# A change to a kernel

A Trainium2 kernel in Tile. Each change is traced through the code before it is run; then its result is given, and at the end why.

## The inputs

The reference program's inputs, by name, type and shape:

~~~text
x: float32 [12500, 256]
src: int32 [212500]
dst: int32 [212500]
edge_type_8: int32 [212500]
edge_weight: float32 [212500]
L0_gnn_weight: float32 [8, 8192]
L0_ffn_attention_mask: float32 [8, 1, 1, 512]
L0_ffn_wr: float32 [256, 1]
L0_ffn_br: float32 [1]
L0_ffn_w1: float32 [256, 1024]
L0_ffn_b1: float32 [1024]
L0_ffn_w2: float32 [1024, 256]
L0_ffn_b2: float32 [256]
L1_gnn_W: float32 [256, 256]
L1_gnn_att_src: float32 [4, 64]
L1_gnn_att_dst: float32 [4, 64]
L1_gnn_bias: float32 [256]
L1_ffn_Wg: float32 [256, 8]
L1_ffn_bg: float32 [8]
L1_ffn_W1: float32 [8, 256, 512]
L1_ffn_b1: float32 [8, 512]
L1_ffn_W2: float32 [8, 512, 256]
L1_ffn_b2: float32 [8, 256]
~~~

## The kernel

This version passes the check below. Parts that the changes do not touch are left out, as marked.

~~~python
import heapq
from contextlib import ExitStack, nullcontext
import concourse.bass as bass
import concourse.tile as tile
from concourse import mybir
from concourse._compat import with_exitstack
F32 = mybir.dt.float32
BF16 = mybir.dt.bfloat16
I32 = mybir.dt.int32
AF = mybir.ActivationFunctionType
OP = mybir.AluOpType
AX = mybir.AxisListType
# ... lines 13 to 16 left out
PSUM = bass.MemoryType.PSUM
P = 128
EPS = 1e-5
BIG = 1.0e38
LOWEST = -3.0e38
# ... lines 22 to 24 left out
WIN = 96
HALO = 64
BIN = 512
GS = 30
SUB = 6
class Plan:
    def __init__(self):
        self.todo, self.n, self.now = [], 0, -1
    def put(self, step, work):
        heapq.heappush(self.todo, (max(step, self.now), self.n, work))
        self.n += 1
    def follow(self, step, work):
        def part():
            wait = next(work, None)
            if wait is not None:
                self.put(self.now + wait, part)
        self.put(step, part)
    def queue(self, line, step, work):
        def parts():
            yield from work
            line.pop(0)
            if line:
                self.follow(self.now + 1, line[0])
        line.append(parts())
        if len(line) == 1:
            self.follow(step, line[0])
    def run(self):
        while self.todo:
            self.now, _, work = heapq.heappop(self.todo)
            work()
def count_before(nc, wk, psr, flags, before, ones, NM):
    pw = psr.tile([P, NM], F32, name="cb_w")
    nc.tensor.matmul(pw, before, flags, start=True, stop=True)
    pt = psr.tile([P, NM], F32, name="cb_t")
    nc.tensor.matmul(pt, ones, flags, start=True, stop=True)
    tot = wk.tile([P, NM], F32, name="cb_tot")
    nc.vector.tensor_copy(tot, pt)
    run = wk.tile([P, NM], F32, name="cb_run")
    nc.vector.tensor_tensor_scan(run, tot, tot, 0.0, op0=OP.add, op1=OP.max)
    nc.vector.tensor_tensor(run, run, tot, op=OP.subtract)
    nc.vector.tensor_tensor(run, run, pw, op=OP.add)
    return run
@with_exitstack
def gnn_ffn_kernel(ctx: ExitStack, tc: tile.TileContext, x, src, dst, etype, eweight, w_rel, wr, br,
                   fw1, fb1, fw2, fb2, W, att_src, att_dst, bias, Wg, bg, W1, b1, W2, b2, out):
    nc = tc.nc
    N, D = x.shape
# ... lines 72 to 77 left out
    NE, _, EH = W1.shape
    assert D == 256 and H * CH == D and SB * NB == D
    NM = -(-N // P)
    TAIL = N - (NM - 1) * P
    NK = -(-(N + 1) // P)
    C = -(-E // (P * P))
# ... lines 84 to 90 left out
    TOPK = max(1, N // 2)
    TOPK = TOPK - 1 if TOPK > 1 else 1
# ... lines 93 to 95 left out
        return bass.AP(tensor=ap1d.tensor, offset=ap1d.offset, ap=[[0, P], [1, n]])
    const = ctx.enter_context(tc.tile_pool(name="const", bufs=1))
    dram = ctx.enter_context(tc.tile_pool(name="dram", bufs=1, space=DRAM))
    T0 = dram.tile([N * R, D], F32, name="T0")
# ... lines 100 to 106 left out
    T1A = dram.tile([N, D + H], F32, name="T1A")
# ... lines 108 to 110 left out
    NT = -(-E // P)
    NGR = -(-NT // GS)
# ... lines 113 to 119 left out
    nc.gpsimd.iota(jp, pattern=[[1, P]], base=0, channel_multiplier=-1)
    col = const.tile([P, P], F32, name="col")
    nc.gpsimd.iota(col, pattern=[[1, P]], base=0, channel_multiplier=0,
                   allow_small_or_imprecise_dtypes=True)
    ident = const.tile([P, P], F32, name="ident")
    nc.vector.tensor_scalar(ident, jp, 0.0, None, op0=OP.is_equal)
    before = const.tile([P, P], F32, name="before")
    nc.vector.tensor_scalar(before, jp, 0.0, None, op0=OP.is_gt)
    after = const.tile([P, P], F32, name="after")
    nc.vector.tensor_scalar(after, jp, 0.0, None, op0=OP.is_lt)
# ... lines 130 to 133 left out
    ones = const.tile([P, P], F32, name="ones")
    nc.vector.memset(ones, 1.0)
    node = const.tile([P, NM], F32, name="node")
    nc.gpsimd.iota(node, pattern=[[P, NM]], base=0, channel_multiplier=1,
                   allow_small_or_imprecise_dtypes=True)
# ... lines 139 to 149 left out
        G = mv.shape[1]
# ... lines 151 to 177 left out
    def gather(o, table, idx):
        return nc.gpsimd.indirect_dma_start(out=o, out_offset=None, in_=table,
                                            in_offset=bass.IndirectOffsetOnAxis(ap=idx, axis=0))
# ... lines 181 to 197 left out
                key = wk.tile([P, 1], F32, name="key")
# ... lines 199 to 237 left out
    SRCC = dram.tile([P, P * C], I32, name="SRCC")
    ROWC = dram.tile([P, P * C], I32, name="ROWC")
    EWC = dram.tile([P, P * C], F32, name="EWC")
    LCC = dram.tile([P, P * C], F32, name="LCC")
# ... lines 242 to 273 left out
        nc.vector.scalar_tensor_tensor(rowF, srcF, float(R), typR, op0=OP.mult, op1=OP.add)
# ... lines 275 to 279 left out
        nc.vector.tensor_reduce(falls, fall, axis=AX.X, op=OP.add)
# ... lines 281 to 307 left out
        for i, (t, nat, around, dt) in enumerate(((NS, KSN, 0.0, F32), (NBR, NBN, -FAR, F32), (DM, DMN, 0.0, BF16))):
# ... lines 309 to 314 left out
        nc.gpsimd.iota(step, pattern=[[241, C]], base=704, channel_multiplier=241 * C)
# ... lines 316 to 319 left out
        lc = pp.tile([P, LR], F32, name="lc")
# ... lines 321 to 323 left out
        nc.vector.tensor_scalar(fall, lc, 0.0, 0.0, op0=OP.is_lt, op1=OP.add, accum_out=viol[:, 0:1])
        nc.vector.tensor_scalar(fall, lc, WIN - 0.5, 0.0, op0=OP.is_gt, op1=OP.add, accum_out=viol[:, 1:2])
        later = pp.tile([P, LR], F32, name="later")
        nc.sync.dma_start(later, bass.AP(tensor=DSTT.tensor, offset=DSTT.offset + HALO, ap=[[LR, P], [1, LR]]))
        nc.vector.tensor_tensor(later, later, dstF, op=OP.is_equal)
        nc.vector.scalar_tensor_tensor(fall, dstF, float(N), later, op0=OP.is_lt, op1=OP.mult,
                                       accum_out=viol[:, 2:3])
# ... lines 331 to 334 left out
        nc.vector.tensor_reduce(total, viol, axis=AX.X, op=OP.add)
# ... lines 336 to 339 left out
        rowC = pp.tile([P, P * C], I32, name="rowC")
        srcC = pp.tile([P, P * C], I32, name="srcC")
        ewC = pp.tile([P, P * C], F32, name="ewC")
        lcC = pp.tile([P, P * C], F32, name="lcC")
# ... lines 344 to 355 left out
    with ExitStack() as ta:
        wp = ta.enter_context(tc.tile_pool(name="ta_w", bufs=1))
        xp_ = ta.enter_context(tc.tile_pool(name="ta_x", bufs=3))
        sm = ta.enter_context(tc.tile_pool(name="ta_s", bufs=3))
        tb_ = ta.enter_context(tc.tile_pool(name="ta_t", bufs=3))
        pst = ta.enter_context(tc.tile_pool(name="ta_pt", bufs=2, space=PSUM))
# ... lines 362 to 369 left out
        for ms in GROUPS:
# ... lines 371 to 375 left out
            for i, m in enumerate(ms):
                xn = xp_.tile([P, D], F32, name="xn")
                normalized(xn, xg[:, i, :], mv[:, i, :])
                pt = pst.tile([P, 2, P], F32, name="pt")
                for k in range(2):
                    transpose(pt[:, k, :], xn[:, k * P:(k + 1) * P])
                xT = xp_.tile([P, 2, P], F32, name="xT")
                evac(xT, pt)
                tb = tb_.tile([P, R, 2, P], F32, name="tb")
                for k in range(2):
                    for r4 in range(0, R, 4):
                        pm = psm.tile([P, 4, P], F32, name="pm")
                        nc.tensor.matmul(pm, xT[:, k, :], BD[:, k, r4:r4 + 4, :], start=True, stop=True)
                        evac(tb[:, r4:r4 + 4, k, :], pm)
                nc.sync.dma_start(T0n[m * P:m * P + rows(m), :],
                                  tb[:rows(m)].rearrange("p r k o -> p (r k o)"))
    KH = FH // P
# ... lines 393 to 399 stand in the diff
        brB = wp.tile([P, 1], F32, name="brB")
        nc.sync.dma_start(brB, bcast(br, 1))
        w1s = wp.tile([P, 2, FH], F32, name="w1s")
        nc.sync.dma_start(w1s, fw1.rearrange("(k p) h -> p k h", p=P))
        w2s = wp.tile([P, KH, D], F32, name="w2s")
        nc.sync.dma_start(w2s, fw2.rearrange("(k p) d -> p k d", p=P))
        b2B = wp.tile([P, D], F32, name="b2B")
        nc.sync.dma_start(b2B, bcast(fb2, D))
        b1s = wp.tile([P, KH], F32, name="b1s")
        Wa = wp.tile([P, 2, D + 2 * H], F32, name="Wa")
        nc.sync.dma_start(Wa[:, :, :D], W.rearrange("(k p) d -> p k d", p=P))
        with ExitStack() as su:
# ... lines 412 to 425 left out
            for k in range(2):
# ... lines 427 to 429 left out
                for i in range(2):
                    pb = pss.tile([P, P], F32, name="pb")
                    transpose(pb, Wa[:, i, k * P:(k + 1) * P])
                    nc.vector.tensor_copy(WT_[:, k, i * P:(i + 1) * P], pb)
            for i in range(2):
                pb = pss.tile([P, P], F32, name="pb")
                for k in range(2):
# ... lines 437 to 443 stand in the diff
            yield 1
            xn = wk.tile([P, D], F32, name="xn")
            normalized(xn, X[:, m, :], MV[:, m, :])
            junk = wk.tile([P, D], F32, name="junk")
            nc.vector.scalar_tensor_tensor(junk, xn, 1.0, wrB, op0=OP.mult, op1=OP.mult,
                                           accum_out=WT[:, m:m + 1])
# ... lines 450 to 511 stand in the diff
            wk = ff.enter_context(tc.tile_pool(name="ff_w", bufs=2))
            pst = ff.enter_context(tc.tile_pool(name="ff_pt", bufs=2, space=PSUM))
            psh = ff.enter_context(tc.tile_pool(name="ff_ph", bufs=3, space=PSUM))
            psy = ff.enter_context(tc.tile_pool(name="ff_py", bufs=3, space=PSUM))
            for ms in GROUPS:
                G = len(ms)
                xT = wk.tile([P, 2, 4 * P], F32, name="xT")
                for i, m in enumerate(ms):
                    xn = wk.tile([P, D], F32, name="xn")
                    normalized(xn, X[:, m, :], MV[:, m, :])
                    pt = pst.tile([P, 2, P], F32, name="pt")
# ... lines 523 to 528 left out
                    ph = psh.tile([P, 4 * P], F32, name="ph")
# ... lines 530 to 535 left out
                    py = psy.tile([P, D], F32, name="py")
# ... lines 537 to 550 left out
                    pt = pst.tile([P, 2, P], F32, name="pt")
# ... lines 552 to 555 left out
                    pa = psy.tile([P, D + 2 * H], F32, name="py")
# ... lines 557 to 560 left out
    SLOTS = 256
# ... lines 562 to 573 left out
        wp = st.enter_context(tc.tile_pool(name="rt_w", bufs=1))
# ... lines 575 to 579 left out
        nc.gpsimd.iota(lower, pattern=[[0, 4], [1, NE], [-1, NE]], base=0, channel_multiplier=0,
                       allow_small_or_imprecise_dtypes=True)
        nc.vector.tensor_scalar(lower, lower, 0.0, None, op0=OP.is_gt)
        higher = wp.tile([P, NE, NE], F32, name="higher")
        nc.gpsimd.iota(higher, pattern=[[1, NE], [0, NE]], base=0, channel_multiplier=0,
                       allow_small_or_imprecise_dtypes=True)
        other_ = wp.tile([P, NE, NE], F32, name="other_")
        nc.gpsimd.iota(other_, pattern=[[0, NE], [1, NE]], base=0, channel_multiplier=0,
                       allow_small_or_imprecise_dtypes=True)
# ... lines 589 to 600 left out
        nc.vector.tensor_scalar(start, start, float(REGION), None, op0=OP.mult)
# ... lines 602 to 614 left out
        def route(ms, xg, wk, pst, psc, behind=None):
# ... lines 616 to 631 left out
                xT = wk.tile([P, 2, P], F32, name="xT")
# ... lines 633 to 738 left out
            at = wp.tile([P, 4], I32, name="at")
# ... lines 740 to 743 left out
        return dict(route=route, finish=finish, filled=filled, padded=padded)
    def slots(filled, padded):
        with ExitStack() as mo:
# ... lines 747 to 755 left out
            b2B = wp.tile([P, NE, D], F32, name="b2B")
# ... lines 757 to 759 left out
            at = wp.tile([1, P, 4], I32, name="at")
# ... lines 761 to 766 left out
            pt = pst.tile([P, 2, P], F32, name="pt")
# ... lines 768 to 773 left out
            def group(g, begin):
# ... lines 775 to 777 left out
                for name in (filled if begin else []) + (padded if g == NFULL or begin and g > NFULL else []):
                    tc.add_manual_dep(load.ins, name, mybir.DependencyInfo(
# ... lines 780 to 797 left out
                xT = wk.tile([P, 2, SLOTS], F32, name="xT")
                for i in range(SK):
                    pt = pst.tile([P, 2, P], F32, name="pt")
# ... lines 801 to 807 left out
                        ph = psh.tile([P, 2, SLOTS], F32, name="ph")
# ... lines 809 to 817 left out
                    py = psy.tile([P, D], F32, name="py")
# ... lines 819 to 843 left out
    def windows(psA, done, size=BIN):
# ... lines 845 to 861 left out
        def add(t, lhs, S):
            base = STEPS[t] * 16
            for b in range(base // size, (base + WIN - 1) // size + 1):
                if b not in open_:
                    open_[b] = opened()
                lo, hi = max(base, b * size), min(base + WIN, (b + 1) * size)
                for k in range(2):
                    nc.tensor.matmul(open_[b][k][:, lo - b * size:hi - b * size], lhs(k), S[:, lo - base:hi - base],
                                     start=False, stop=last[b] == t and (size == BIN or k == 1))
# ... lines 871 to 907 stand in the diff
                    xg = wk.tile([P, 4, D], F32, name="xg")
# ... lines 909 to 913 left out
                    for i, m in enumerate(ms):
                        pt = pst.tile([P, 2, P], F32, name="pt")
                        for k in range(2):
                            transpose(pt[:, k, :], aT[:, k, i * P:(i + 1) * P])
                        yield 3
                        nc.vector.tensor_tensor(X[:, m, :], xg[:, i, :], pt.rearrange("p k j -> p (k j)"), op=OP.add)
# ... lines 920 to 926 stand in the diff
                        yield 1
                        pt = pst.tile([P, 2, P], F32, name="pt")
                        for k in range(2):
                            transpose(pt[:, k, :], xn[:, k * P:(k + 1) * P])
                        junk = wk.tile([P, D], F32, name="junk")
                        nc.vector.scalar_tensor_tensor(junk, xn, 1.0, wrB, op0=OP.mult, op1=OP.mult,
                                                       accum_out=WT[:, m:m + 1])
# ... lines 934 to 940 stand in the diff
                        for k in range(2):
                            nc.tensor.matmul(ph[:, :G * P], w1s[:, k, f * P:(f + 1) * P], xT[:, k, :G * P],
                                             start=k == 0, stop=k == 1)
                        nc.scalar.activation(hT[:, f, :G * P], ph[:, :G * P], AF.Gelu_apprx_tanh, bias=b1s[:, f:f + 1])
                        yield 2
                    yield 1
                    for i, m in enumerate(ms):
                        py = pst.tile([P, D], F32, name="pt")
                        for f in range(KH):
                            nc.tensor.matmul(py, hT[:, f, i * P:(i + 1) * P], w2s[:, f, :],
                                             start=f == 0, stop=f == KH - 1)
                            if f % 4 == 3:
# ... lines 953 to 955 left out
                        nc.vector.tensor_tensor(y, py, b2B, op=OP.add)
                        n = rows(m)
                        nc.sync.dma_start(Y[m * P:m * P + n, :], y[:n])
                add = windows(psA, lambda b, sums: plan.queue(line, plan.now + 1, summed(b, sums)))
# ... lines 960 to 972 stand in the diff
                for t in range(NT):
                    if t % SUB == 0:
                        plan.put(t - 8, lambda j=t // SUB: matrices(j))
                    plan.put(t, lambda t=t: fetch(t))
# ... lines 977 to 983 stand in the diff
                def load_y(ms):
                    yg_.append(yp.tile([P, 4, D], F32, name="yg"))
# ... lines 986 to 992 stand in the diff
                for q in range(0, len(GROUPS), 2):
# ... lines 994 to 1016 left out
                    for i, m in enumerate(ms):
# ... lines 1018 to 1026 left out
                        pt = pst.tile([P, 2, P], F32, name="pt")
# ... lines 1028 to 1031 left out
                        pa = psy.tile([P, D + 2 * H], F32, name="py")
                        for k in range(2):
                            nc.tensor.matmul(pa, xT2[:, k, :], Wa[:, k, :], start=k == 0, stop=k == 1)
                        if i == 2:
                            nc.vector.tensor_copy(t1[:, i, :], pa)
                        else:
# ... lines 1038 to 1048 stand in the diff
                wk = mx.enter_context(tc.tile_pool(name="mx_w", bufs=1))
                ge = wk.tile([P, 8], F32, name="ge")
                nc.gpsimd.iota(ge, pattern=[[-16, 8]], base=0, channel_multiplier=1, allow_small_or_imprecise_dtypes=True)
# ... lines 1052 to 1059 left out
                for k in range(3):
                    nc.vector.tensor_copy(ADM[:, :, :, k, :], mix)
                    if k < 2:
# ... lines 1063 to 1069 stand in the diff
            partI = wp.tile([P, 1], F32, name="partI")
            nc.vector.tensor_copy(partI, node[:, 0:1])
            biasC = wp.tile([P, 2, 2], F32, name="biasC")
# ... lines 1073 to 1078 stand in the diff
                n = PAIR // P
                ms = [m for m in range(b * n, (b + 1) * n) if m < NM]
                q, w = divmod(b, 2)
                quad = list(range(4 * q, min(4 * q + 4, NM)))
# ... lines 1083 to 1098 left out
                    pt = pst.tile([P, 2, P], F32, name="pt")
# ... lines 1100 to 1109 left out
            NSUB = -(-NT // SUB)
            rows_, ST_, S_, dm_, group = {}, {}, {}, {}, {}
            latest = [None]
            K = GS * H
            XW = P + 2 * HALO
            mid = slice(HALO, HALO + P)
            def fetch(t):
# ... lines 1117 to 1123 stand in the diff
                                                  ap=[[0, P], [1, SUB * P]]))
            def by_node(j):
# ... lines 1126 to 1137 stand in the diff
                a, n = slots_of(g)
# ... lines 1139 to 1145 stand in the diff
            def scores(g):
                a, n = slots_of(g)
                al = wk.tile([P, GS + 2, H], F32, name="al")
# ... lines 1149 to 1155 stand in the diff
                nc.vector.tensor_copy(al[:, a:n, :], pad[:, a:n, 0, :])
                for k in (1, 2):
                    nc.vector.tensor_tensor(al[:, a:n, :], al[:, a:n, :], pad[:, a:n, k, :], op=OP.add)
# ... lines 1159 to 1168 stand in the diff
                al = group[g]["al"]
                nc.vector.scalar_tensor_tensor(al[:, a:n, :], al[:, a:n, :], 0.2, al[:, a:n, :], op0=OP.mult, op1=OP.max)
                yield 1
                px = psd.tile([P, XW], F32, name="px")
                for o, lo, hi, e in ((0, P - HALO, P, 0), (HALO, 0, P, 1), (HALO + P, 0, HALO, 2)):
                    nc.tensor.matmul(px[:K, o:o + hi - lo], al[:, e:e + GS, :].rearrange("p t h -> p (t h)"),
                                     ident[:, lo:hi], start=True, stop=True)
                yield 2
                px, ks, nb = px[:K], group[g]["ks"], group[g]["nb"]
                f = wk.tile([P, XW], F32, name="f")[:K]
                b = wk.tile([P, XW], F32, name="b")[:K]
                ex = wk.tile([P, XW], F32, name="ex")[:K]
                nc.vector.tensor_tensor_scan(f, nb[:, :XW], px, -FAR, op0=OP.add, op1=OP.max)
                nc.vector.tensor_tensor_scan(b[:, ::-1], nb[:, :0:-1], px[:, ::-1], -FAR, op0=OP.add, op1=OP.max)
                yield 1
                nc.vector.tensor_tensor(f, f, b, op=OP.max)
                nc.vector.tensor_tensor(ex, px, f, op=OP.subtract)
                yield 1
                nc.scalar.activation(ex, ex, AF.Exp)
                yield 1
                nc.vector.scalar_tensor_tensor(ex, ks[:, 1:], -2.0, ex, op0=OP.add, op1=OP.mult)
                nc.vector.tensor_tensor_scan(f, ks[:, :XW], ex, 0.0, op0=OP.mult, op1=OP.add)
                yield 1
                nc.vector.tensor_tensor_scan(b[:, ::-1], ks[:, :0:-1], ex[:, ::-1], 0.0, op0=OP.mult, op1=OP.add)
                nc.vector.tensor_tensor(f[:, mid], f[:, mid], b[:, mid], op=OP.add)
                yield 1
                nc.vector.tensor_tensor(f[:, mid], f[:, mid], ex[:, mid], op=OP.subtract)
                nc.vector.reciprocal(f[:, mid], f[:, mid])
                nc.vector.tensor_tensor(f[:, mid], f[:, mid], ex[:, mid], op=OP.mult)
                yield 2
                pw = psd.tile([P, GS, H], F32, name="pw")
# ... lines 1200 to 1209 stand in the diff
                j, s = divmod(t, SUB)
                add(t, lambda k: rows_[j][:, s, k * P:(k + 1) * P], S_[j][:, s, :])
            for t in range(NT):
                plan.put(t, lambda t=t: fetch(t))
            for j in range(NSUB):
# ... lines 1215 to 1239 stand in the diff
        return rt["filled"], rt["padded"]
    def aggregate(load_row, scale, between):
        with ExitStack() as ag:
# ... lines 1243 to 1251 left out
            for n, (c, q) in enumerate(TILES):
                u = c * P + q
                if u % 8 == 0:
                    with tc.issue_after(adds[max(0, len(adds) - 9)].ins):
                        _, first = nc.values_load_multi_w_load_instructions(
# ... lines 1257 to 1272 left out
    def general():
        with ExitStack() as edges:
            gp = edges.enter_context(tc.tile_pool(name="g_edges", bufs=1))
            srcC = gp.tile([P, P * C], I32, name="srcC")
# ... lines 1277 to 1289 left out
    def general_rgcn(rankC, NS, startI, rankI):
        with ExitStack() as pre:
            pp = pre.enter_context(tc.tile_pool(name="g_prep", bufs=1))
# ... lines 1293 to 1299 left out
            base = pp.tile([P, 1], F32, name="base")
# ... lines 1301 to 1308 left out
            pt = ps.tile([P, P], F32, name="pt")
# ... lines 1310 to 1319 left out
        with ExitStack() as l0a:
            sp = l0a.enter_context(tc.tile_pool(name="search", bufs=1))
            rowC = sp.tile([P, P * C], I32, name="rowC")
            nc.sync.dma_start(rowC, ROWC)
            ewC = sp.tile([P, P * C], F32, name="ewC")
# ... lines 1325 to 1355 left out
                S = wk.tile([P, P], F32, name="S")
# ... lines 1357 to 1359 left out
            with ExitStack() as rk:
                wk = rk.enter_context(tc.tile_pool(name="rk", bufs=1))
                psr = rk.enter_context(tc.tile_pool(name="rk_ps", bufs=1, space=PSUM))
# ... lines 1363 to 1368 left out
                nc.vector.scalar_tensor_tensor(s, tiles_n, float(P), less_n, op0=OP.mult, op1=OP.add)
                nc.vector.tensor_scalar(s, s, -float(NOWHERE), None, op0=OP.add)
                nc.vector.tensor_tensor(s, s, here_n, op=OP.mult)
                nc.vector.tensor_scalar(startI, s, float(NOWHERE), None, op0=OP.add)
# ... lines 1373 to 1380 stand in the diff
                for ms in GROUPS:
                    xg = wk.tile([P, 4, D], F32, name="xg")
                    load_nodes(xg, x, ms, nc.sync)
                    for i, m in enumerate(ms):
# ... lines 1385 to 1413 left out
    def general_gat(edges, srcC, rankC, NS):
        wcp = edges.enter_context(tc.tile_pool(name="wC", bufs=1))
        aw = wcp.tile([P, C * P, H], F32, name="aw")
        with ExitStack() as sf:
            wp = sf.enter_context(tc.tile_pool(name="sf_w", bufs=1))
            ps = sf.enter_context(tc.tile_pool(name="sf_ps", bufs=2, space=PSUM))
            psc = sf.enter_context(tc.tile_pool(name="sf_pc", bufs=1, space=PSUM))
# ... lines 1421 to 1467 left out
                pc = psc.tile([P, 2 * H], F32, name="pc")
# ... lines 1469 to 1584 left out
~~~

## The check

Each version is built for the chip and then run in the instruction-level simulator with its race detector on. The run must end, and the outputs must be finite and agree with the reference within bounds. A version can fail by a data race, a semaphore race, a deadlock, NaN or inf, wrong values, a read of memory that it has not written, or a refusal by the build. The simulator fills memory that was never written with NaN and refuses most reads of bytes that still belong to an earlier tile. Tile gives a tile its slot at its first write; tiles of one tag take their slots in the order in which the code first writes them, while other ready work may be reordered; a deadlock over slots is found when the kernel is built.

## Change 1, to the kernel above

~~~diff
--- before.py
+++ after.py
@@ -393,7 +393,6 @@
     def depths_weights(md):
         wp = md.enter_context(tc.tile_pool(name="md_w", bufs=1))
         X = wp.tile([P, NM, D], F32, name="X")
-        MV = wp.tile([P, NM, 2], F32, name="MV")
         WT = wp.tile([P, NM], F32, name="WT")
         wrB = wp.tile([P, D], F32, name="wrB")
         nc.sync.dma_start(wrB, bcast(wr, D))
@@ -437,7 +436,7 @@
                     nc.tensor.matmul(pb[:, :2 * H], WT_[:, k, i * P:(i + 1) * P], attT[:, k, :],
                                      start=k == 0, stop=k == 1)
                 nc.vector.tensor_copy(Wa[:, i, D:], pb[:, :2 * H])
-        return dict(X=X, MV=MV, WT=WT, wrB=wrB, brB=brB, w1s=w1s, w2s=w2s, b2B=b2B, b1s=b1s, Wa=Wa)
+        return dict(X=X, WT=WT, wrB=wrB, brB=brB, w1s=w1s, w2s=w2s, b2B=b2B, b1s=b1s, Wa=Wa)
     def routed(X, MV, WT, wrB, ms, wk):
         ln_stats(X[:, ms[0]:ms[0] + len(ms), :], MV[:, ms[0]:ms[0] + len(ms), :], wk)
         for m in ms:
@@ -450,62 +449,71 @@
     def choose(WT):
         with ExitStack() as tk:
             wk = tk.enter_context(tc.tile_pool(name="tk_w", bufs=2))
-            w1_ = tk.enter_context(tc.tile_pool(name="tk_1", bufs=1))
-            pst = tk.enter_context(tc.tile_pool(name="tk_ps", bufs=1, space=PSUM))
-            key = w1_.tile([P, NM], F32, name="key")
-            nc.vector.tensor_copy(key, WT)
-            if TAIL < P:
-                inv = w1_.tile([P, 1], F32, name="inv")
-                nc.vector.tensor_scalar(inv, node[:, NM - 1:NM], float(N), LOWEST, op0=OP.is_ge, op1=OP.mult)
-                val = w1_.tile([P, 1], F32, name="val")
-                nc.vector.tensor_scalar(val, node[:, NM - 1:NM], float(N), None, op0=OP.is_lt)
-                nc.vector.scalar_tensor_tensor(key[:, NM - 1:NM], key[:, NM - 1:NM], val, inv,
-                                               op0=OP.mult, op1=OP.add)
-            DIG, TRY = 3, 7
-            shifts = list(range(30 - DIG, -1, -DIG))
-            steps = w1_.tile([P, len(shifts) + 1, TRY], I32, name="steps")
-            nc.gpsimd.iota(steps, pattern=[[0, len(shifts) + 1], [1, TRY]], base=1, channel_multiplier=0)
-            for k, b in enumerate([30] + shifts):
-                nc.vector.tensor_scalar(steps[:, k, :], steps[:, k, :], b, None, op0=OP.logical_shift_left)
-            def count(thr, op, n=1):
-                hits = wk.tile([P, TRY, NM], F32, name="hits")
-                cnt = wk.tile([P, TRY], F32, name="cnt")
-                nc.vector.tensor_tensor(hits[:, :n], key[:, None, :].to_broadcast([P, n, NM]),
-                                        thr[:, :, None].to_broadcast([P, n, NM]), op=op)
-                nc.vector.tensor_reduce(cnt[:, :n], hits[:, :n], axis=AX.X, op=OP.add)
-                pc = pst.tile([P, TRY], F32, name="pc", bufs=2)
-                nc.tensor.matmul(pc[:, :n], ones, cnt[:, :n], start=True, stop=True)
-                return hits[:, 0], pc[:, :n]
-            zero = w1_.tile([P, 1], F32, name="zero")
-            nc.vector.memset(zero, 0.0)
-            _, pc = count(zero, OP.is_ge)
-            flip = w1_.tile([P, 1], I32, name="flip")
-            nc.vector.tensor_scalar(flip, pc, TOPK - 0.5, -1.0, op0=OP.is_lt, op1=OP.mult)
-            bits = w1_.tile([P, 1], I32, name="bits")
-            nc.vector.memset(bits, 0)
-            for k, b in enumerate([30] + shifts):
-                n = TRY if k else 1
-                cand = wk.tile([P, TRY], I32, name="cand")
-                nc.vector.tensor_tensor(cand[:, :n], steps[:, k, :n], bits.to_broadcast([P, n]), op=OP.bitwise_or)
-                nc.vector.tensor_tensor(cand[:, :n], cand[:, :n], flip.to_broadcast([P, n]), op=OP.bitwise_xor)
-                _, pc = count(cand[:, :n].bitcast(F32), OP.is_ge, n)
-                fit = wk.tile([P, TRY], F32, name="fit")
-                digit = wk.tile([P, 1], F32, name="digit")
-                nc.vector.tensor_scalar(fit[:, :n], pc, TOPK - 0.5, 0.0, op0=OP.is_ge, op1=OP.add, accum_out=digit)
-                sel = wk.tile([P, 1], I32, name="sel")
-                nc.vector.tensor_scalar(sel, digit, float(1 << b), None, op0=OP.mult)
-                nc.vector.tensor_tensor(bits, bits, sel, op=OP.bitwise_or)
-            nc.vector.tensor_tensor(bits, bits, flip, op=OP.bitwise_xor)
-            thr = bits.bitcast(F32)
-            above, pc = count(thr, OP.is_gt)
-            need = w1_.tile([P, 1], F32, name="need")
-            nc.vector.tensor_scalar(need, pc, -1.0, float(TOPK), op0=OP.mult, op1=OP.add)
-            ties = w1_.tile([P, NM], F32, name="ties")
-            nc.vector.tensor_scalar(ties, key, thr, None, op0=OP.is_equal)
-            rank = count_before(nc, w1_, pst, ties, before, ones, NM)
-            nc.vector.scalar_tensor_tensor(ties, rank, need, ties, op0=OP.is_lt, op1=OP.mult)
-            nc.vector.tensor_tensor(ties, ties, above, op=OP.add)
-            nc.vector.tensor_tensor(WT, WT, ties, op=OP.mult)
+            pst = tk.enter_context(tc.tile_pool(name="tk_ps", bufs=2, space=PSUM))
+            for _ in choosing(WT, wk, (pst, "pc")):
+                pass
+    def choosing(WT, wk, pst):
+        def once(cols, name, dt=F32):
+            return wk.tile([P, cols], dt, name=name, bufs=1)
+        key = once(NM, "key")
+        nc.vector.tensor_copy(key, WT)
+        if TAIL < P:
+            inv = once(1, "inv")
+            nc.vector.tensor_scalar(inv, node[:, NM - 1:NM], float(N), LOWEST, op0=OP.is_ge, op1=OP.mult)
+            val = once(1, "val")
+            nc.vector.tensor_scalar(val, node[:, NM - 1:NM], float(N), None, op0=OP.is_lt)
+            nc.vector.scalar_tensor_tensor(key[:, NM - 1:NM], key[:, NM - 1:NM], val, inv, op0=OP.mult, op1=OP.add)
+        DIG, TRY = 3, 7
+        shifts = [30] + list(range(30 - DIG, -1, -DIG))
+        steps = wk.tile([P, len(shifts), TRY], I32, name="steps", bufs=1)
+        nc.gpsimd.iota(steps, pattern=[[0, len(shifts)], [1, TRY]], base=1, channel_multiplier=0)
+        for k, b in enumerate(shifts):
+            nc.vector.tensor_scalar(steps[:, k, :], steps[:, k, :], b, None, op0=OP.logical_shift_left)
+        def count(thr, op, n=1):
+            hits = wk.tile([P, TRY, NM], F32, name="hits", bufs=1)
+            cnt = wk.tile([P, TRY], F32, name="cnt", bufs=1)
+            nc.vector.tensor_tensor(hits[:, :n], key[:, None, :].to_broadcast([P, n, NM]),
+                                    thr[:, :, None].to_broadcast([P, n, NM]), op=op)
+            nc.vector.tensor_reduce(cnt[:, :n], hits[:, :n], axis=AX.X, op=OP.add)
+            pc = pst[0].tile([P, TRY], F32, name=pst[1])
+            nc.tensor.matmul(pc[:, :n], ones, cnt[:, :n], start=True, stop=True)
+            return hits[:, 0], pc[:, :n]
+        zero = once(1, "zero")
+        nc.vector.memset(zero, 0.0)
+        _, pc = count(zero, OP.is_ge)
+        yield 1
+        flip, bits = once(1, "flip", I32), once(1, "bits", I32)
+        nc.vector.tensor_scalar(flip, pc, TOPK - 0.5, -1.0, op0=OP.is_lt, op1=OP.mult)
+        nc.vector.memset(bits, 0)
+        for k, b in enumerate(shifts):
+            n = TRY if k else 1
+            cand = once(TRY, "cand", I32)
+            nc.vector.tensor_tensor(cand[:, :n], steps[:, k, :n], bits.to_broadcast([P, n]), op=OP.bitwise_or)
+            nc.vector.tensor_tensor(cand[:, :n], cand[:, :n], flip.to_broadcast([P, n]), op=OP.bitwise_xor)
+            _, pc = count(cand[:, :n].bitcast(F32), OP.is_ge, n)
+            yield 1
+            fit, digit, sel = once(TRY, "fit"), once(1, "digit"), once(1, "sel", I32)
+            nc.vector.tensor_scalar(fit[:, :n], pc, TOPK - 0.5, 0.0, op0=OP.is_ge, op1=OP.add, accum_out=digit)
+            nc.vector.tensor_scalar(sel, digit, float(1 << b), None, op0=OP.mult)
+            nc.vector.tensor_tensor(bits, bits, sel, op=OP.bitwise_or)
+        nc.vector.tensor_tensor(bits, bits, flip, op=OP.bitwise_xor)
+        thr = bits.bitcast(F32)
+        above, pc = count(thr, OP.is_gt)
+        yield 1
+        need, ties, rank, tot = once(1, "need"), once(NM, "ties"), once(NM, "rank"), once(NM, "tot")
+        nc.vector.tensor_scalar(need, pc, -1.0, float(TOPK), op0=OP.mult, op1=OP.add)
+        nc.vector.tensor_scalar(ties, key, thr, None, op0=OP.is_equal)
+        pt = pst[0].tile([P, NM], F32, name=pst[1])
+        nc.tensor.matmul(pt, ones, ties, start=True, stop=True)
+        nc.vector.tensor_copy(tot, pt)
+        pw = pst[0].tile([P, NM], F32, name=pst[1])
+        nc.tensor.matmul(pw, before, ties, start=True, stop=True)
+        nc.vector.tensor_tensor_scan(rank, tot, tot, 0.0, op0=OP.add, op1=OP.max)
+        nc.vector.tensor_tensor(rank, rank, tot, op=OP.subtract)
+        nc.vector.tensor_tensor(rank, rank, pw, op=OP.add)
+        nc.vector.scalar_tensor_tensor(ties, rank, need, ties, op0=OP.is_lt, op1=OP.mult)
+        nc.vector.tensor_tensor(ties, ties, above, op=OP.add)
+        nc.vector.tensor_tensor(WT, WT, ties, op=OP.mult)
     def ffn(d, tables):
         X, MV, WT, w1s, w2s, b2B, b1s, Wa = (d[k] for k in ("X", "MV", "WT", "w1s", "w2s", "b2B", "b1s", "Wa"))
         with ExitStack() as ff:
@@ -871,37 +879,44 @@
             for b in [b for b in open_ if last[b] == t]:
                 done(b, open_.pop(b))
         return add
-    def one_hot(wk, lcC, t, n, **kw):
+    CUT = 20 * SUB
+    def by_cuts(plan, pool, name, table, dt, ahead):
+        cuts = {}
+        def load(k):
+            n = min(CUT, NT - k * CUT)
+            cuts[k] = pool.tile([P, CUT], dt, name=name)
+            nc.sync.dma_start(cuts[k][:, :n], table[:, k * CUT:k * CUT + n])
+        for k in range(-(-NT // CUT)):
+            plan.put(k * CUT - ahead, lambda k=k: load(k))
+        return lambda t, n: cuts[t // CUT][:, t % CUT:t % CUT + n]
+    def one_hot(wk, lc, n, **kw):
         S = wk.tile([P, SUB, WIN], F32, name="S", **kw)
-        nc.vector.tensor_tensor(S[:, :n], lcC[:, t:t + n, None].to_broadcast([P, n, WIN]),
+        nc.vector.tensor_tensor(S[:, :n], lc[:, :, None].to_broadcast([P, n, WIN]),
                                 col[:, None, :WIN].to_broadcast([P, n, WIN]), op=OP.is_equal)
         return S
     def even():
         with ExitStack() as ev:
             evp = ev.enter_context(tc.tile_pool(name="ev", bufs=1))
             AD = evp.tile([P, NM + 1, H], F32, name="AD")
-            lcC = evp.tile([P, P * C], F32, name="lcC")
-            nc.sync.dma_start(lcC, LCC)
-            even_depths(AD, lcC)
-            written = even_gat(AD, lcC)
+            even_depths(AD)
+            written = even_gat(AD)
         slots(*written)
-    def even_depths(AD, lcC):
+    def even_depths(AD):
         with ExitStack() as md:
-            cp = md.enter_context(tc.tile_pool(name="r1_c", bufs=1))
-            rowC = cp.tile([P, P * C], I32, name="rowC")
-            nc.sync.dma_start(rowC, ROWC)
-            ewC = cp.tile([P, P * C], F32, name="ewC")
-            nc.sync.dma_start(ewC, EWC)
             d = depths_weights(md)
             X, WT, wrB, brB, w1s, w2s, b2B, b1s, Wa = (
                 d[k] for k in ("X", "WT", "wrB", "brB", "w1s", "w2s", "b2B", "b1s", "Wa"))
             with ExitStack() as r1:
                 wk = r1.enter_context(tc.tile_pool(name="r1_w", bufs=1))
-                rw = r1.enter_context(tc.tile_pool(name="r1_r", bufs=16))
+                rw = r1.enter_context(tc.tile_pool(name="r1_r", bufs=20))
+                cp = r1.enter_context(tc.tile_pool(name="r1_c", bufs=2))
                 psA = r1.enter_context(tc.tile_pool(name="r1_pa", bufs=2, space=PSUM))
                 psh = r1.enter_context(tc.tile_pool(name="r1_ph", bufs=2, space=PSUM))
                 pst = r1.enter_context(tc.tile_pool(name="r1_pt", bufs=2, space=PSUM))
-                plan, line = Plan(), []
+                plan, line, line2 = Plan(), [], []
+                rowC = by_cuts(plan, cp, "rowC", ROWC, I32, 60)
+                ewC = by_cuts(plan, cp, "ewC", EWC, F32, 60)
+                lcC = by_cuts(plan, cp, "lcC", LCC, F32, 60)
                 def summed(b, sums):
                     ms = [m for m in range(b * BIN // P, (b + 1) * BIN // P) if m < NM]
                     G = len(ms)
@@ -920,7 +935,7 @@
                     mv = wk.tile([P, 4, 2], F32, name="mv")
                     ln_stats(X[:, ms[0]:ms[0] + G, :], mv[:, :G], wk)
                     yield 1
-                    xT = wk.tile([P, 2, 4 * P], F32, name="xT")
+                    xT = wk.tile([P, 2, 4 * P], F32, name="xT", bufs=2)
                     for i, m in enumerate(ms):
                         xn = wk.tile([P, D], F32, name="xn", bufs=2)
                         normalized(xn, X[:, m, :], mv[:, i, :])
@@ -934,7 +949,12 @@
                         nc.vector.tensor_tensor(X[:, m, :], X[:, m, :], xn, op=OP.add)
                         yield 2
                         evac(xT[:, :, i * P:(i + 1) * P], pt)
-                    yield 2
+                    plan.queue(line2, plan.now + 2, worked(ms, xT))
+                    if ms[-1] == NM - 1:
+                        nc.vector.tensor_scalar(WT, WT, brB, None, op0=OP.add)
+                        plan.follow(plan.now + 1, choosing(WT, wk, (pst, "pt")))
+                def worked(ms, xT):
+                    G = len(ms)
                     hT = wk.tile([P, KH, 4 * P], F32, name="hT")
                     for f in range(KH):
                         ph = psh.tile([P, 4 * P], F32, name="ph")
@@ -960,13 +980,13 @@
                 rows_, S_ = {}, {}
                 def matrices(j):
                     n = min(SUB, NT - j * SUB)
-                    S = one_hot(wk, lcC, j * SUB, n, bufs=4)
+                    S = one_hot(wk, lcC(j * SUB, n), n, bufs=4)
                     nc.vector.tensor_tensor(S[:, :n], S[:, :n],
-                                            ewC[:, j * SUB:j * SUB + n, None].to_broadcast([P, n, WIN]), op=OP.mult)
+                                            ewC(j * SUB, n)[:, :, None].to_broadcast([P, n, WIN]), op=OP.mult)
                     S_[j] = S
                 def fetch(t):
                     rows_[t] = rw.tile([P, D], F32, name="row")
-                    gather(rows_[t], T0, rowC[:, t:t + 1])
+                    gather(rows_[t], T0, rowC(t, 1))
                 def use(t):
                     g = rows_.pop(t)
                     add(t, lambda k: g[:, k * P:(k + 1) * P], S_[t // SUB][:, t % SUB, :])
@@ -977,7 +997,6 @@
                     plan.put(t + 3, lambda t=t: use(t))
                 with tc.manual_schedule(engines=ORDERED):
                     plan.run()
-                nc.vector.tensor_scalar(WT, WT, brB, None, op0=OP.add)
             with ExitStack() as cb:
                 yp = cb.enter_context(tc.tile_pool(name="cb_y", bufs=8))
                 yg_ = []
@@ -986,7 +1005,6 @@
                     load_nodes(yg_[-1], Y, ms, nc.sync)
                 for ms in GROUPS[:8]:
                     load_y(ms)
-                choose(WT)
                 wk = cb.enter_context(tc.tile_pool(name="cb_w", bufs=3))
                 pst = cb.enter_context(tc.tile_pool(name="cb_pt", bufs=4, space=PSUM))
                 psy = cb.enter_context(tc.tile_pool(name="cb_py", bufs=4, space=PSUM))
@@ -1038,11 +1056,9 @@
                             nc.scalar.activation(t1[:, i, :], pa, AF.Copy)
                         nc.sync.dma_start(T1A[m * P:m * P + n, :], t1[:n, i, :D + H])
                     nc.vector.tensor_copy(AD[:, ms[0]:ms[0] + len(ms), :], t1[:, :len(ms), D + H:])
-    def even_gat(AD, lcC):
+    def even_gat(AD):
         with ExitStack() as ga:
             wp = ga.enter_context(tc.tile_pool(name="ga_1", bufs=1))
-            srcC = wp.tile([P, P * C], I32, name="srcC")
-            nc.sync.dma_start(srcC, SRCC)
             ADM = wp.tile([P, 8, NM, 3, H], BF16, name="ADM")
             nc.vector.memset(AD[:, NM, :], 0.0)
             with ExitStack() as mx:
@@ -1063,7 +1079,7 @@
                         nc.vector.tensor_tensor(mix, mix, ADM[:, :, :, k, :], op=OP.subtract)
             rt = router(ga)
             wk = ga.enter_context(tc.tile_pool(name="ga_w", bufs=2))
-            rw = ga.enter_context(tc.tile_pool(name="ga_r", bufs=12))
+            rw = ga.enter_context(tc.tile_pool(name="ga_r", bufs=13))
             psA = ga.enter_context(tc.tile_pool(name="ga_pa", bufs=2, space=PSUM))
             psd = ga.enter_context(tc.tile_pool(name="ga_pd", bufs=1, space=PSUM))
             pst = ga.enter_context(tc.tile_pool(name="ga_pt", bufs=3, space=PSUM))
@@ -1073,6 +1089,17 @@
             nc.sync.dma_start(biasC[:, :, 0], bias.rearrange("(k p) -> p k", p=P))
             nc.vector.tensor_scalar(biasC[:, :, 1], biasC[:, :, 0], -1.0, None, op0=OP.mult)
             plan, line = Plan(), []
+            srcC = by_cuts(plan, wk, "srcC", SRCC, I32, 60)
+            lcC = by_cuts(plan, wk, "lcC", LCC, F32, 0)
+            size = [GS] * ((NT - 2 * GS) // GS)
+            for part in (GS, 3 * SUB, 2 * SUB, 2 * SUB):
+                size.append(min(part, NT - sum(size)))
+            while sum(size) < NT:
+                size.append(min(GS, NT - sum(size)))
+            size = [n for n in size if n > 0]
+            begin = [sum(size[:g]) for g in range(len(size))]
+            of = {t // SUB: g for g in range(len(size)) for t in range(begin[g], begin[g] + size[g])}
+            assert all(t % SUB == 0 for t in begin) and begin[-1] + GS <= NGR * GS
             PAIR = 256
             xg_ = {}
             def summed(b, sums):
@@ -1117,7 +1144,7 @@
                 j, s = divmod(t, SUB)
                 if s == 0:
                     rows_[j] = rw.tile([P, SUB, D + H], F32, name="rows")
-                latest[0] = gather(rows_[j][:, s, :], T1A, srcC[:, t:t + 1])
+                latest[0] = gather(rows_[j][:, s, :], T1A, srcC(t, 1))
             def places(j):
                 dm_[j] = wk.tile([P, SUB * P], BF16, name="dmB")
                 nc.sync.dma_start(dm_[j], bass.AP(tensor=DMN.tensor, offset=DMN.offset + HALO + j * SUB * P,
@@ -1126,12 +1153,12 @@
                 ST_[j] = wk.tile([P, SUB * P], BF16, name="ST", bufs=GS // SUB + 1)
                 nc.vector.tensor_scalar(ST_[j], dm_.pop(j), partI, None, op0=OP.is_equal)
             def slots_of(g):
-                return 2 if g else 1, min(GS + 2, NT - g * GS + 1)
+                return 2 if g else 1, min(size[g] + 2, NT - begin[g] + 1)
             def masks(g):
                 ks = wk.tile([P, XW + 1], F32, name="ks")
                 nb = wk.tile([P, XW + 1], F32, name="nb")
                 for m_, nat in ((ks, KSN), (nb, NBN)):
-                    nc.sync.dma_start(m_[:K], bass.AP(tensor=nat.tensor, offset=nat.offset + g * GS * P,
+                    nc.sync.dma_start(m_[:K], bass.AP(tensor=nat.tensor, offset=nat.offset + begin[g] * P,
                                                       ap=[[P, GS], [0, H], [1, XW + 1]]))
                 group[g] = dict(ks=ks[:K], nb=nb[:K])
             def destinations(g, lo, hi):
@@ -1139,7 +1166,7 @@
                 if "pad" not in group[g]:
                     group[g]["pad"] = psd.tile([P, GS + 2, 3, H], F32, name="pad")
                 for s in range(max(a, lo), min(n, hi)):
-                    t = g * GS - 1 + s
+                    t = begin[g] - 1 + s
                     m, h = divmod(STEPS[t], 8)
                     nc.tensor.matmul(group[g]["pad"][:, s], ST_[t // SUB][:, t % SUB * P:(t % SUB + 1) * P],
                                      ADM[:, h, m], start=True, stop=True)
@@ -1149,7 +1176,7 @@
                 if g == 0:
                     nc.vector.memset(al[:, 0, :], 0.0)
                 else:
-                    nc.vector.tensor_copy(al[:, 0:2, :], group[g - 1]["al"][:, GS:, :])
+                    nc.vector.tensor_copy(al[:, 0:2, :], group[g - 1]["al"][:, size[g - 1]:size[g - 1] + 2, :])
                 if n < GS + 2:
                     nc.vector.memset(al[:, n:, :], 0.0)
                 pad = group[g]["pad"]
@@ -1159,10 +1186,10 @@
                 group[g]["al"] = al
             def sources(g, j):
                 a, n = slots_of(g)
-                lo, hi = max(a, j * SUB - g * GS + 1), min(n, (j + 1) * SUB - g * GS + 1)
+                lo, hi = max(a, j * SUB - begin[g] + 1), min(n, (j + 1) * SUB - begin[g] + 1)
                 if lo < hi:
                     al = group[g]["al"][:, lo:hi, :]
-                    r = lo + g * GS - 1 - j * SUB
+                    r = lo + begin[g] - 1 - j * SUB
                     nc.vector.tensor_tensor(al, al, rows_[j][:, r:r + hi - lo, D:], op=OP.add)
             def softmax(g):
                 a, n = slots_of(g)
@@ -1200,10 +1227,12 @@
                 transpose(pw.rearrange("p t h -> p (t h)"), f[:, mid])
                 group[g]["w"] = pw
             def matrices(j):
-                S_[j] = one_hot(wk, lcC, j * SUB, min(SUB, NT - j * SUB), bufs=3)
+                n = min(SUB, NT - j * SUB)
+                S_[j] = one_hot(wk, lcC(j * SUB, n), n, bufs=3)
             def weigh(j):
                 c = min(SUB, NT - j * SUB)
-                g, o = divmod(j * SUB, GS)
+                g = of[j]
+                o = j * SUB - begin[g]
                 r = rows_[j][:, :c, :D].rearrange("p t (h c) -> p t h c", h=H)
                 nc.vector.tensor_tensor(r, r, group[g]["w"][:, o:o + c, :, None].to_broadcast([P, c, H, CH]), op=OP.mult)
             def use(t):
@@ -1215,25 +1244,26 @@
                 t = j * SUB
                 plan.put(t - 24, lambda j=j: places(j))
                 plan.put(t - 12, lambda j=j: by_node(j))
-            for g in range(NGR):
-                t = g * GS
+            latest_use = 0
+            for g, t in enumerate(begin):
+                n = size[g]
                 plan.put(t - 5, lambda g=g: masks(g))
-                for k in range(GS // SUB + 1):
+                blocks = range(t // SUB, -(-(t + n) // SUB))
+                for k in range(len(blocks) + 1):
                     lo = k * SUB + 1
                     plan.put(t + max(k * SUB - 9, -5), lambda g=g, lo=lo: destinations(g, lo, lo + SUB))
-                plan.put(t + GS - 8, lambda g=g: scores(g))
-                for k in range(GS // SUB + 1):
+                plan.put(t + n - 8, lambda g=g: scores(g))
+                for k in range(len(blocks) + 1):
                     j = t // SUB + k
                     if j < NSUB:
-                        plan.put(max(t + GS - 5 + k, t + min(k * SUB + SUB - 1, GS) + 3), lambda g=g, j=j: sources(g, j))
-                plan.follow(t + GS + 3, softmax(g))
-                for k in range(GS // SUB):
-                    j = t // SUB + k
-                    if j < NSUB:
-                        plan.put(t + GS + 12 + k * SUB, lambda j=j: matrices(j))
-                        plan.put(t + GS + 15 + k * SUB, lambda j=j: weigh(j))
-                        for s in range(min(SUB, NT - j * SUB)):
-                            plan.put(t + GS + 19 + k * SUB + s, lambda t=j * SUB + s: use(t))
+                        plan.put(max(t + n - 5 + k, t + min(k * SUB + SUB - 1, n) + 3), lambda g=g, j=j: sources(g, j))
+                plan.follow(t + n + 3, softmax(g))
+                for k, j in enumerate(blocks):
+                    plan.put(t + n + 12 + k * SUB, lambda j=j: matrices(j))
+                    plan.put(t + n + 15 + k * SUB, lambda j=j: weigh(j))
+                    for s in range(min(SUB, NT - j * SUB)):
+                        latest_use = max(latest_use, t + n + 19 + k * SUB + s)
+                        plan.put(latest_use, lambda t=j * SUB + s: use(t))
             with tc.manual_schedule(engines=ORDERED):
                 plan.run()
             rt["finish"]()
@@ -1373,8 +1403,9 @@
     def general_depths(startI, rankI):
         with ExitStack() as md:
             d = depths_weights(md)
-            X, MV, WT, wrB, brB = d["X"], d["MV"], d["WT"], d["wrB"], d["brB"]
+            X, WT, wrB, brB = d["X"], d["WT"], d["wrB"], d["brB"]
             wp = md.enter_context(tc.tile_pool(name="gd_w", bufs=1))
+            MV = d["MV"] = wp.tile([P, NM, 2], F32, name="MV")
             aD = wp.tile([P, NM, 2 * H], F32, name="aD")
             with ExitStack() as r1:
                 wk = r1.enter_context(tc.tile_pool(name="r1_w", bufs=3))
~~~

### Trace

1. The diff, hunk by hunk.
 - `depths_weights`: tile `MV` and its dict entry removed.
 - `choose`: body becomes the generator `choosing(WT, wk, pst)`; each `pc`, `pt`, `pw` comes from one PSUM tag; SBUF temporaries have bufs=1.
 - `by_cuts`: index tables loaded 120 columns at a time into a rotating tag; `one_hot` takes a slice.
 - `even`, `even_depths`: resident `lcC`, `rowC`, `ewC` replaced by cuts (bufs=2); `row` goes from 16 to 20 slots.
 - `summed`: `xT` gets bufs=2; the FFN part becomes `worked` on `line2`; the bias add on `WT` and `choosing` follow the last bin.
 - `even_gat`: `srcC`, `lcC` by cuts, `rows` 12 to 13; groups of variable `size` and `begin`; DRAM offsets `begin[g] * P`; new steps for scores, sources, softmax, matrices, weigh, use.
 - `general_depths`: its own `MV`.

2. `MV`. Does any reader lose its bytes? `MV = d["MV"] = wp.tile(...)` restores the key that `ffn` unpacks, and `general_depths` has the local name for `routed`. The even path unpacks no `MV`. Closed.

3. Cuts in layer 0. CUT = 20 * SUB = 120. Cut 0 is put at -60, becoming step -1, with a smaller sequence number than `matrices(0)`, so it is written first. Cut 1 loads at step 60; its first reader is `matrices(20)` at 112. Cut 2 loads at 180 into cut 0's slot, whose last reader is `fetch(119)` at 119. A block of 6 never straddles a multiple of 120. The last load uses `n = min(CUT, NT - k * CUT)` and readers stop at NT. No slot waits on a later read.

4. Cuts in the GAT. `lcC` has ahead 0: cut 1 loads at 120, and block 20 is read at least 12 steps after its group ends. Cut 0's last matrices come near step 114 + 42 = 156, while cut 2 loads at 240. `srcC` with ahead 60 matches step 3. Closed.

5. `choosing` beside `worked` on tag `pt`, two slots. Can three holders meet? `summed` holds one across its yield and `worked` holds `py` across `f`. `choosing` is followed only from the last `summed`, after its last `evac`, so the holders become `worked` and `choosing`. Every `pc` is read right after its yield, before the next `count` writes. At the end `pt` is copied to `tot` before `pw` is written. Two holders suffice, since slots come from a free pool. `hits` with bufs=1 is read as `above` with no later `count`. `WT` gets its last `accum_out` before the bias add. Closed on the printed lines.

6. `xT` with two slots. Bin b+2 first writes `xT` after all of summed b+1 and half of its own work. `worked` b reads `xT` only in the `ph` loop, about 2*KH steps after its start. KH's value is in left-out lines; nothing printed shows a lag of two bins.

7. Group sizes. Let B = 30 * ((NT - 60) // 30). The remainder NT - B is 60 to 89, cut into 30, 18, 12, 12 and a rest. For remainder 69: 30, 18, 12, 9; the last begin is B + 60, and B + 90 <= NGR * GS = B + 90 holds. For remainder 73 or more the last begin is B + 72, and B + 102 exceeds B + 90; remainder 60 also breaks the assert. NT's value is left out, so this stays a possibility only. Masks for a short group still read 30 tiles, inside the table when the assert holds.

8. Carry between groups: `al[:, size[g - 1]:size[g - 1] + 2, :]` takes the last two tiles. With size 18 and n = 20, slots 18 and 19 are tiles begin+17 and begin+18, which are slots 0 and 1 of the next. Correct.

9. The weights. `pw = psd.tile([P, GS, H], F32, name="pw")`, with `psd` at bufs=1, and `group[g]["w"] = pw`: `weigh` reads the PSUM tile itself. When is it written and last read? `softmax` starts at t + n + 3, and its yields before `pw` are 1+2+1+1+1+1+1+2 = 10, so the write is at t + n + 13. Reads are at t + n + 15 + 6k.
 - Middle groups, 30 then 30: old reads at t+45, 51, 57, 63, 69; the next write is at t+30+43 = t+73. The old tile is fully read first.
 - The last 30 at t followed by 18 at t+30: old reads still end at t+69. The new write is at t+30+18+13 = t+61, before the old reads at 63 and 69.

10. Is that only a short wait of TensorE? The new group's first `weigh` is at t+30+18+15 = t+63. The heap order on VectorE is then: old k=3 (63, smaller number), new k=0 (63), old k=4 (69). New k=0 reads the new `pw`. The new `pw` cannot be written until the single slot is released, which needs old k=4. Old k=4 stands behind new k=0 on VectorE. With `tc.manual_schedule(engines=ORDERED)` keeping that order, the cycle is: VectorE weigh new k=0, TensorE transpose into `pw`, release of old `pw`, VectorE weigh old k=4. With that order kept, nothing on VectorE overtakes. The contents of `ORDERED` are left out; a plan that interleaves VectorE work by step makes it likely that VectorE is in it.

11. Does `latest_use` help? It delays only `use(t)`: old uses end at t+78 and new ones wait for that. It keeps the matmul order but does not move `weigh` or the `pw` write. From 18 to 12 the old last read is at t'+18+15+12 = t'+45 and the new first read at t'+18+12+15 = t'+45, old first by number, so no cycle there. The 30-to-18 step alone closes it, and it occurs for every NT of at least 66.

12. S tiles, bufs=3, near the same point: old k=3 at 60, new k=0 at 60, old k=4 at 66, new k=1 at 66. The last one waits for uses at 67 to 72, additional pressure on the same queues.

13. Weighing: cuts, `choosing`, `xT` and `MV` hold up. The assert of step 7 depends on an unseen NT. The cycle over the one `pw` slot follows from printed steps for a normal NT, and should be found at the build as a slot deadlock. The forecast is a deadlock at the transition from a group of 30 to one of 18.

Verdict before the run: it deadlocks (chance of passing: 12 in 100).

### Result

The version deadlocked.

~~~text
DeadlockException: Deadlock detected!
Tile pw_134345 (needed by I-134346, InstMatmult from kernel.py::148) is waiting for a slot of tag 'pw' (without tag= or offset=, a tile's tag is its name) of pool 'ga_pd' (bufs=1); all of that tag's slots are held by pw_134097.
If the tiles on a line above must be live at the same time, raise bufs= for their tag or give some of them another tag.
  line 1612, in kernel: with _tile.TileContext(nc) as tc:
~~~

## Trying a fix

Steps 9 and 10 found it: `pw_134345`, wanted by `I-134346`, is the next group's `pw`, and `pw_134097` the older one in the only slot of tag `pw` in `ga_pd`. Overlapping groups need separate weights; the short groups squeeze `S` (step 12), `ks` and `nb`, and the carry too.

~~~diff
--- before.py
+++ after.py
@@ -1140,4 +1140,5 @@
             K = GS * H
             XW = P + 2 * HALO
+            pws = psd.tile([P, 4, GS, H], F32, name="pw")
             mid = slice(HALO, HALO + P)
             def fetch(t):
@@ -1161,8 +1162,8 @@
                     nc.sync.dma_start(m_[:K], bass.AP(tensor=nat.tensor, offset=nat.offset + begin[g] * P,
                                                       ap=[[P, GS], [0, H], [1, XW + 1]]))
-                group[g] = dict(ks=ks[:K], nb=nb[:K])
+                group.setdefault(g, {}).update(ks=ks[:K], nb=nb[:K])
             def destinations(g, lo, hi):
                 a, n = slots_of(g)
-                if "pad" not in group[g]:
+                if "pad" not in group.setdefault(g, {}):
                     group[g]["pad"] = psd.tile([P, GS + 2, 3, H], F32, name="pad")
                 for s in range(max(a, lo), min(n, hi)):
@@ -1224,5 +1225,5 @@
                 nc.vector.tensor_tensor(f[:, mid], f[:, mid], ex[:, mid], op=OP.mult)
                 yield 2
-                pw = psd.tile([P, GS, H], F32, name="pw")
+                pw = pws[:, g % 4]
                 transpose(pw.rearrange("p t h -> p (t h)"), f[:, mid])
                 group[g]["w"] = pw
@@ -1245,13 +1246,13 @@
                 plan.put(t - 24, lambda j=j: places(j))
                 plan.put(t - 12, lambda j=j: by_node(j))
-            latest_use = 0
+            latest_use, turn, ends = 0, 0, {}
             for g, t in enumerate(begin):
                 n = size[g]
-                plan.put(t - 5, lambda g=g: masks(g))
+                plan.put(max(t - 5, begin[g - 1] + 11 if g > 1 else 0), lambda g=g: masks(g))
                 blocks = range(t // SUB, -(-(t + n) // SUB))
                 for k in range(len(blocks) + 1):
                     lo = k * SUB + 1
                     plan.put(t + max(k * SUB - 9, -5), lambda g=g, lo=lo: destinations(g, lo, lo + SUB))
-                plan.put(t + n - 8, lambda g=g: scores(g))
+                plan.put(max(t + n - 8, t + 4), lambda g=g: scores(g))
                 for k in range(len(blocks) + 1):
                     j = t // SUB + k
@@ -1260,9 +1261,11 @@
                 plan.follow(t + n + 3, softmax(g))
                 for k, j in enumerate(blocks):
-                    plan.put(t + n + 12 + k * SUB, lambda j=j: matrices(j))
-                    plan.put(t + n + 15 + k * SUB, lambda j=j: weigh(j))
+                    turn = max(turn, t + n + 12 + k * SUB, ends.get(j - 3, 0))
+                    plan.put(turn, lambda j=j: matrices(j))
+                    plan.put(turn + 3, lambda j=j: weigh(j))
                     for s in range(min(SUB, NT - j * SUB)):
-                        latest_use = max(latest_use, t + n + 19 + k * SUB + s)
+                        latest_use = max(latest_use, turn + 7 + s)
                         plan.put(latest_use, lambda t=j * SUB + s: use(t))
+                    ends[j] = latest_use
             with tc.manual_schedule(engines=ORDERED):
                 plan.run()
~~~

One `pw` tile with four parts fits one PSUM bank, so no later group waits for a slot. `matrices` now follows the uses of three blocks before; masks and scores of short groups follow the older reads and the carry's activation. The bank orders transposes and weighing by program order. Risks remain: bunched uses may press on the two slots of `ga_pa`, and left-out lines of `summed` may rely on the spacing. A pass is likelier than not. Chance of passing: 62 in 100.

The patched version passed the check.

The run confirms that the whole patch cures the fault; it was not run on a chip. The spacing of `matrices`, `masks` and `scores` was never tested alone. The patch keeps the short groups but gives up some overlap. "need separate weights" is too strong: later steps would also do; "the next group's" is inferred. `size` still breaks the assert where a remainder is 60, or 73 or more.

## Why change 1 failed

Tile gives a tile its slot at its first write, so with bufs=1 the next `pw` must wait for the last `weigh` of the one before. The wait is harmless until an instruction that needs the new tile, or work queued behind its write, stands ahead of that `weigh` on an ordered engine. Equal groups of 30 protected these lines: the old read at t+69 preceded the write at t+73.

On a chip. The build stops while the instructions are being ordered, so no program exists and nothing reaches a chip.

The trace in hindsight. The forecast was right. Steps 9 and 10 decided it, and their numbers recount. One claim is false: step 11's "no cycle there" for 18 to 12 compares only the `pw` reads. With `t` again the start of the last 30, the 18's third `matrices` at t+72 finds all three `S` slots held, and the first to free waits for the old uses that end at t+78. TensorE reaches the 12's `pw` write at t+73 before those uses finish, and that write needs the 18's last `weigh` at t+75, behind `matrices` on VectorE. With both engines kept in plan order that is a second cycle in the failing version; the 30-to-18 one stops the build first. The patched version removes both: its `pw` needs no new slot, and its `matrices` waits in the plan for the uses of three blocks before.

Step 8 checks which slots the carry takes, but not when. In the failing version a last group of 10 tiles or fewer runs `scores` at t+n-8, before the activation of the previous group at t+3. The patch puts `scores` at t+4 or later; whether the check's NT gives so short a group is not shown.

Step 10 rested on the left-out contents of `ORDERED`; the message shows the slot wait it inferred, though not the pair.

Step 7's doubt is settled for the check's NT, since the build got past the assert. Step 6 left the lag of `worked` open because KH is unseen, so step 13 goes further than the printed lines when it says that `xT` holds up; the patched version keeps that `xT` and passed. The values of step 5's `choosing` went unchecked in the failing run; the patched version, which keeps it, passed with values within bounds.

To carry over. When a change makes group lengths unequal in a step-based plan, recompute for each unequal neighbouring pair the old group's last read of every single-slot tile against the new group's first write and first read. For a tag with more slots, compare with whichever of the tiles then holding its slots is released first. Where no slot is free, a new reader placed ahead of the old read that would free one, on the same ordered engine, closes a cycle. So does any instruction ahead of that read that waits for work queued behind the new write.
